# A change to a kernel

A Trainium2 kernel in Tile for eight cores. Each change is traced through the code before it is run; then its result is given, and at the end why.

## The inputs

From the reference program:

~~~python
kernel_name = 'mk_adj_resnorm_d2_adj_r2_9b1f3f'
~~~

The reference program's inputs, by name, type and shape, before any split over the cores:

~~~text
x: bfloat16 [8, 1024, 256]
adj: bfloat16 [1024, 1024]
L0_gnn_W: bfloat16 [256, 256]
L0_gnn_a: bfloat16 [512, 1]
L0_gnn_beta: bfloat16 [1]
L1_gnn_w3_w: bfloat16 [256, 512]
L1_gnn_w3_b: bfloat16 [256]
L1_gnn_u3_w: bfloat16 [256, 256]
L1_gnn_u3_b: bfloat16 [256]
L1_gnn_w4_w: bfloat16 [256, 512]
L1_gnn_w4_b: bfloat16 [256]
L1_gnn_w5_w: bfloat16 [256, 512]
L1_gnn_w5_b: bfloat16 [256]
L1_gnn_u5_w: bfloat16 [256, 256]
L1_gnn_u5_b: bfloat16 [256]
~~~

## The kernel

This version passes the check below.

~~~python
from contextlib import ExitStack
import concourse.bass as bass
import concourse.tile as tile
from concourse import mybir
from concourse.kernels.custom_comms.operand import get_peer_info
from concourse.libnrt import ArmIdentity
from concourse.masks import make_identity
F32 = mybir.dt.float32
BF = mybir.dt.bfloat16
HF = mybir.dt.float16
AF = mybir.ActivationFunctionType
OP = mybir.AluOpType
ET = mybir.EngineType
P = 128
N = 1024
D = 256
T = 8
H = 512
EPS = 1e-5
ATTENTION_ORDER = """
px.0.0 px.0.1 wx xe.0.0 wa.1.0 wa.1.1 xe.0.1 wb.0 wb.1 p2.0 wa.0.0 wa.0.1 cw px.1.0 px.1.1 ps.0 sc.0 xe.1.0 xe.1.1 p2.1 sm.0 s8.0 lh.0 s2.0 lah.0 s8.1 lh.1 s2.1 lah.1 ps.1 sc.1 sm.1 ph.0 hx.0 ph.1 hx.1 pt ph.2 ph.3 hx.2 ato hx.3 lk.1 w4f ms.0 w4e la.1 bet lp.1 lk.2 wm u5f nx.0 xp.0 u3f ms.1 d3f rd.0 u5e bc w5f u3e la.2 dg.0 lp.2 tA.0 nx.1 xp.1 bias lk.3 tB.0 eA.0 ms.2 eB.0 lp.3 atA.0 lk.4 nx.2 atB.0 xp.2 rd.1 m.0 la.3 dg.1 lp.4 lk.5 ms.3 tA.1 eA.1 tB.1 rd.2 x.0 la.4 xm.0 dg.2 es.0 eB.1 nx.3 atA.1 lp.5 bn.0 ag.0 la.5 ve.0 rs.0 atB.1 tA.2 xp.3 lk.6 m.1 rd.3 no.0 xm.1 eA.2 tB.2 x.1 dg.3 atA.2 eB.2 lp.6 ms.4 nx.4 es.1 w5e bn.1 ag.1 d3e atB.2 ve.1 m.2 rs.1 tA.3 ms.5 fa.0.0 eA.3 th.0 fa.0.1 tB.3 x.2 kh.0 xm.2 xp.4 nx.5 es.2 no.1 atA.3 la.6 bn.2 eB.3 rd.4 th.1 ag.2 ve.2 dg.4 xp.5 rs.2 kh.1 atB.3 m.3 xm.3 x.3 tA.4 ms.6 rd.5 nx.6 tB.4 no.2 eA.4 eB.4 lk.7 fa.1.0 dg.5 fa.1.1 es.3 bn.3 la.7 atA.4 atB.4 ag.3 xp.6 tA.5 m.4 lp.7 tB.5 ms.7 x.4 eA.5 fa.2.1 ve.3 rs.3 xm.4 rd.6 nx.7 no.3 fa.2.0 es.4 eB.5 bn.4 xp.7 atA.5 dg.6 atB.5 m.5 tA.6 eA.6 ag.4 tB.6 fa.3.0 ve.4 rd.7 rs.4 no.4 fa.3.1 dg.7 x.5 xm.5 eB.6 tA.7 es.5 bn.5 eA.7 atA.6 ag.5 ve.5 atB.6 th.2 m.6 x.6 rs.5 kh.2 th.3 fa.4.1 tB.7 no.5 xt.6 u.6 eB.7 kh.3 bn.6 atA.7 atB.7 xx.7 ag.6 th.4 fa.5.1 ve.6 fa.4.0 rs.6 va.7 kh.4 ub.7 no.6 th.5 fa.5.0 bn.7 th.6 ag.7 u3c.1 kh.5 kh.6 ve.7 rs.7 no.7 fa.6.1 fa.6.0 th.7 fa.7.0 tb fa.7.1 eaD.0 eaD.1 u3c.0 eaA.0 eaA.1 kh.7
"""
ELU_PE = []
FOLDS = {"w5": lambda nc: nc.scalar.copy, "u5": lambda nc: nc.scalar.copy, "d3": lambda nc: nc.scalar.copy}
XT_ACT = ((1, 0), (0, 1))
S8_ACT = (0, 1)
WARM = 5
SPLIT = 640
LAST_CHUNKS = [(0, 256, 0), (256, 256, 1), (512, 256, 2), (768, 128, 3), (896, 128, 0)]
LAST_ORDER = """
hbT.1 lo.1 lo.0 back.1 back.0 lo.2 bk.1 bk.0 hi.0 u3.0.0 la.0 hi.2 w4.0.0 u3.0.1 u3.2.0 w4.0.1 la.2 r.0.0 w4.2.0 r.0.1 u3.2.1 r.2.0
w4.2.1 d3.0.1 d3.0.0 r.2.1 z.0.1 rh.0.0 d3.2.0 d3.2.1 z.0.0 hbT.0 z.2.1 z.2.0 rh.2.0 hbT.2 rh.0.1 hb.4.0 w5.0.1 rh.2.1 zh.0 u5.0.1
zp.0 w5.0.0 zh.2 u5.0.0 hv.0.1 hv.0.0 zm.0.1 zm.0.0 w5.2.1 ad.0.1 u5.2.1 ad.0.0 hv.2.1 hi.1 tot.0 w5.2.0 zm.2.1 u5.2.0 bn.1 ag.1
hbT.3 u3.1.0 la.1 hv.2.0 w4.1.0 bn.0 r.1.0 zp.2 ag.0 u3.1.1 zm.2.0 w4.1.1 ve.1 ad.2.0 r.1.1 ad.2.1 rh.1.1 rs.1 ve.0 lo.3 rh.1.0
tot.2 nb.1 rs.0 og.1 bn.5 sd.1 d3.1.1 d3.1.0 bn.4 ag.5 z.1.1 ve.5 hi.3 w5.1.0 z.1.0 la.3 rs.5 u5.1.0 og.0 w5.1.1 u5.1.1 sd.0 hi.4
nb.5 u3.4.0 hv.1.0 ag.4 hv.1.1 u3.3.0 zh.1 ve.4 zp.1 u3.3.1 zm.1.0 ad.1.0 rs.4 la.4 w4.3.0 w4.3.1 og.5 zm.1.1 u3.4.1 ad.1.1 w4.4.0
r.3.1 r.3.0 tot.1 w4.4.1 w5.4.0 r.4.0 og.4 bn.2 r.4.1 w5.3.0 rh.3.0 d3.3.0 d3.3.1 ag.2 z.3.1 z.3.0 sd.5 w5.3.1 bn.3 rh.4.1 w5.4.1
rh.4.0 d3.4.1 d3.4.0 rh.3.1 sd.4 ve.2 z.4.1 u5.4.1 u5.4.0 z.4.0 rs.2 ag.3 ve.3 zh.3 rs.3 base.4 nb.3 hv.4.1 og.2 zh.4 u5.3.0 hv.4.0
zm.4.1 u5.3.1 neg.4 hv.3.0 zm.4.0 sd.2 tot.4 zp.3 hv.3.1 zm.3.0 zm.3.1 ad.3.0 og.3 ad.3.1 tot.3 bn.7 ag.7 sd.3 ve.7 rs.7 bn.6 ag.6
ve.6 rs.6 og.7 og.6 sd.7 sd.6
"""
def input_shard_spec():
    return {"x": (("core_a", "core_b", "hbm"), None, None)}
def kernel(tc, ins, outs):
    nc = tc.nc
    x = ins["x"][0]
    adj = ins["adj"]
    out = outs[0]
    groups = [list(range(8))]
    with (
        tc.sbuf_pool(name="const", bufs=1) as cst,
        tc.sbuf_pool(name="state", bufs=1) as st,
        tc.sbuf_pool(name="work", bufs=2) as wk,
        tc.sbuf_pool(name="att", bufs=3) as at,
        tc.sbuf_pool(name="small", bufs=6) as sm,
        tc.psum_pool(name="psb", bufs=2) as psB,
        tc.psum_pool(name="psa", bufs=1) as psA,
        tc.manual_schedule(engines={ET.PE, ET.DVE, ET.Activation, ET.Pool, ET.SP}),
        ExitStack() as stack,
    ):
        x_nat = cst.tile([P, T, D], BF, name="x_nat")
        xr = x.rearrange("(t p) d -> p t d", p=P)
        w_nat = cst.tile([P, 2, D], BF, name="w_nat")
        arow = cst.tile([P, 512], BF, name="arow")
        ga = ins["L0_gnn_a"].rearrange("f o -> o f")
        nc.sync.dma_start(out=x_nat[:, 0:4], in_=xr[:, 0:4])
        nc.sync.dma_start(out=w_nat[:], in_=ins["L0_gnn_W"].rearrange("(k p) f -> p k f", p=P))
        for a in (1, 0):
            nc.sync.dma_start(out=arow[:, a * D:(a + 1) * D], in_=ga[:, a * D:(a + 1) * D].broadcast_to([P, D]))
        nc.sync.dma_start(out=x_nat[:, 4:8], in_=xr[:, 4:8])
        adj_nat = [cst.tile([P, N], BF, name=f"adj{t}") for t in range(T)]
        nc.sync.dma_start(out=adj_nat[0][:], in_=adj[0:P, :])
        beta = cst.tile([P, 1], BF, name="beta")
        nc.sync.dma_start(out=beta[:], in_=ins["L0_gnn_beta"].rearrange("(o f) -> o f", o=1).broadcast_to([P, 1]))
        pid = nc.sync.partition_id()
        adj_own = cst.tile([P, N], BF, name="adj_own")
        nc.sync.dma_start(out=adj_own[:], in_=adj[bass.ds(pid * P, P), :])
        wraw = {}
        for nm, w in (("L1_gnn_w4_w", 512), ("L1_gnn_u3_w", 256), ("L1_gnn_w5_w", 512), ("L1_gnn_u5_w", 256), ("L1_gnn_w3_w", 512)):
            wraw[nm] = cst.tile([P, 2, w], BF, name="raw_" + nm)
        def load_adj(*ts):
            for t in ts:
                nc.sync.dma_start(out=adj_nat[t][:], in_=adj[t * P:(t + 1) * P, :])
        def load_w(*nms):
            for nm in nms:
                nc.sync.dma_start(out=wraw[nm][:], in_=ins[nm].rearrange("(o p) i -> p o i", p=P))
        load_adj(1)
        load_w("L1_gnn_w4_w", "L1_gnn_u3_w")
        load_adj(2)
        load_w("L1_gnn_w5_w", "L1_gnn_u5_w", "L1_gnn_w3_w")
        load_adj(3, 4, 5, 6, 7)
        braw = cst.tile([P, 5, 2], BF, name="braw")
        for k, nm in enumerate(("L1_gnn_w3_b", "L1_gnn_u3_b", "L1_gnn_w4_b", "L1_gnn_w5_b", "L1_gnn_u5_b")):
            nc.sync.dma_start(out=braw[:, k, :], in_=ins[nm].rearrange("(o p) -> p o", p=P))
        ident = cst.tile([P, P], BF, name="ident")
        make_identity(nc, ident[:])
        warm = cst.tile([P, H], BF, name="warm")
        nc.vector.memset(warm[:], 0.0)
        nhalf = cst.tile([P, 4], F32, name="nhalf")
        nc.vector.memset(nhalf[:], -0.5)
        nident = cst.tile([P, P], BF, name="nident")
        nc.vector.tensor_scalar(nident[:], ident[:], -1.0, None, OP.mult)
        betaf = cst.tile([P, 1], F32, name="betaf")
        sig = cst.tile([P, 1], F32, name="sig")
        dgb = cst.tile([P, P], BF, name="dgb")
        bias_r = cst.tile([P, 2], F32, name="bias_r")
        bias_z = cst.tile([P, 2], F32, name="bias_z")
        bias_h = cst.tile([P, 2], F32, name="bias_h")
        adjT_own = cst.tile([P, T, P], BF, name="adjT_own")
        adjT = cst.tile([P, T, T, P], BF, name="adjT")
        wT = {k: cst.tile([P, 2, D], BF, name="wT_" + k) for k in ("w4", "u3", "d3", "w5", "u5")}
        xT = cst.tile([P, 2, N], BF, name="xT")
        hext = cst.tile([P, T, D], BF, name="hext")
        s1 = [cst.tile([P, 4], F32, name=f"s1{c}") for c in range(2)]
        s1_02 = [cst.tile([P, 4], F32, name=f"s1_02{c}") for c in range(2)]
        s2b08 = cst.tile([P, N], HF, name="s2b08")
        s2b02 = cst.tile([P, N], HF, name="s2b02")
        hN = [st.tile([P, T, D], BF, name=f"hN{s}") for s in range(3)]
        hT = [st.tile([P, 2, N], BF, name=f"hT{s}") for s in range(3)]
        every = [st.tile([P, 8, D], BF, name=f"every{t}") for t in range(T)]
        wp = psB.tile([P, H], F32, tag="hp", name="wp")
        for q in range(WARM):
            nc.tensor.matmul(wp[:], warm[:, 0:P], warm[:], start=True, stop=True)
        wa = [cst.tile([P, 2], F32, name=f"wa{a}") for a in range(2)]
        wa1 = cst.tile([P, 2], BF, name="wa1")
        wa2b = [cst.tile([P, P], BF, name=f"wa2b{k}") for k in range(2)]
        pxs, p2s, s1p, es = {}, {}, {}, {}
        def half_cols(c):
            return slice(c * H, (c + 1) * H)
        def w_times_a(a, k):
            scr = wk.tile([P, D], F32, name="scr")
            nc.vector.tensor_tensor_reduce(scr[:], w_nat[:, k, :], arow[:, a * D:(a + 1) * D], 1.0, 0.0, OP.mult, OP.add, wa[a][:, k:k + 1])
        def spread_wa(k):
            nc.vector.tensor_copy(wa2b[k][:], wa[1][:, k:k + 1].broadcast_to([P, P]))
        def keep_wa1():
            nc.vector.tensor_copy(wa1[:], wa[0][:])
        def turn_x(c, k):
            px = pxs[c, k] = psB.tile([P, H], BF, tag=("tr", "hp")[c], name="px")
            for q in range(4):
                nc.tensor.transpose(px[:, q * P:(q + 1) * P], x_nat[:, 4 * c + q, k * P:(k + 1) * P], ident[:])
        def keep_x(c, k):
            (nc.scalar.copy if XT_ACT[c][k] else nc.vector.tensor_copy)(xT[:, k, half_cols(c)], pxs[c, k][:])
        def sum2(c):
            p2s[c] = psA.tile([P, H], F32, tag=f"acc{c}0", name="p2")
            for k in range(2):
                nc.tensor.matmul(p2s[c][:], wa2b[k][:], xT[:, k, half_cols(c)], start=k == 0, stop=k == 1)
        def sum1(c):
            s1p[c] = psA.tile([P, 4], F32, tag=f"acc{c}1", name="ps1")
            for t in range(4):
                for k in range(2):
                    nc.tensor.matmul(s1p[c][:, t:t + 1], xT[:, k, (4 * c + t) * P:(4 * c + t + 1) * P], wa1[:, k:k + 1], start=k == 0, stop=k == 1)
        def keep_s1(c):
            nc.vector.tensor_copy(s1[c][:], s1p[c][:])
        def fifth_s1(c):
            nc.vector.tensor_scalar(s1_02[c][:], s1[c][:], 0.2, None, OP.mult)
        def keep_08(c):
            if S8_ACT[c]:
                nc.scalar.mul(s2b08[:, half_cols(c)], p2s[c][:], 0.8)
            else:
                nc.vector.tensor_scalar(s2b08[:, half_cols(c)], p2s[c][:], 0.8, None, OP.mult)
        def keep_02(c):
            nc.vector.tensor_scalar(s2b02[:, half_cols(c)], s2b08[:, half_cols(c)], 0.25, None, OP.mult)
        def lh(c):
            if not c:
                es[0] = at.tile([P, N], HF, name="lk")
            nc.vector.tensor_scalar(es[0][:, half_cols(c)], s2b08[:, half_cols(c)], s1[0][:, 0:1], s1_02[0][:, 0:1], OP.add, OP.max)
        def lah(c):
            nc.vector.tensor_tensor(es[0][:, half_cols(c)], es[0][:, half_cols(c)], s2b02[:, half_cols(c)], OP.add)
        def warm_one():
            wp = psB.tile([P, H], F32, tag="hp", name="wp")
            nc.tensor.matmul(wp[:], warm[:, 0:P], warm[:], start=True, stop=True)
        xw = {}
        def x_times_w(i):
            xw[i] = psA.tile([P, 2, D], F32, tag=("acc01", "acc11", "acc00", "acc10")[i], name="ph")
            for q in range(2):
                for k in range(2):
                    nc.tensor.matmul(xw[i][:, q, :], xT[:, k, (2 * i + q) * P:(2 * i + q + 1) * P], w_nat[:, k, :], start=k == 0, stop=k == 1)
        def keep_xw(i):
            nc.scalar.copy(hext[:, 2 * i:2 * i + 2, :], xw[i][:])
        own = {}
        def turn_adj():
            own["pt"] = psB.tile([P, T, P], BF, tag="tr", name="pt")
            for mt in range(T):
                nc.tensor.transpose(own["pt"][:, mt, :], adj_own[:, mt * P:(mt + 1) * P], ident[:])
        def keep_adj():
            nc.scalar.copy(adjT_own[:], own["pt"][:])
        agc = ExitStack()
        adj_cc = agc.enter_context(tc.collective(replica_groups=groups, shared_outs=[adjT[:]], sems=1))
        def send_adj():
            own["inc"] = adj_cc.remote_dma_broadcast_einops(adjT[:], adjT_own[:], remote_sem=adj_cc.sems[0], repeat="R p t n -> S p R t n")
        def await_adj():
            adj_cc.wait_inc(adj_cc.sems[0], own["inc"], acquire=[adjT[:]])
            agc.close()
        spec = {
            "w4": [("L1_gnn_w4_w", 0, 1), ("L1_gnn_w4_w", 1, 1)],
            "u3": [("L1_gnn_u3_w", 0, 1)],
            "w5": [("L1_gnn_w5_w", 0, 1), ("L1_gnn_w5_w", 1, 1)],
            "u5": [("L1_gnn_u5_w", 0, 1)],
            "d3": [("L1_gnn_w3_w", 0, 1), ("L1_gnn_w3_w", 1, 1), ("L1_gnn_w4_w", 0, -1), ("L1_gnn_w4_w", 1, -1)],
        }
        folded = {}
        def weights(key, slot):
            pw = (psB if slot in ("tr", "hp") else psA).tile([P, 2, D], F32, tag=slot, name="pw")
            terms = spec[key]
            for ik in range(2):
                for o in range(2):
                    for q, (nm, half, sg) in enumerate(terms):
                        nc.tensor.matmul(pw[:, ik, o * P:(o + 1) * P], wraw[nm][:, o, half * D + ik * P:half * D + (ik + 1) * P],
                                         ident[:] if sg > 0 else nident[:], start=q == 0, stop=q == len(terms) - 1)
            folded[key] = pw
        def keep_weights(key, copy):
            copy(wT[key][:], folded.pop(key)[:])
        pes, dens, rdens, dgs, ptrs, peTs, hps, parts, lns, pht = ({} for _ in range(10))
        def lk(t):
            es[t] = at.tile([P, N], HF, name="lk")
            nc.vector.tensor_scalar(es[t][:], s2b08[:], s1[t // 4][:, t % 4:t % 4 + 1], s1_02[t // 4][:, t % 4:t % 4 + 1], OP.add, OP.max)
        def la(t):
            nc.vector.tensor_tensor(es[t][:, 0:SPLIT], es[t][:, 0:SPLIT], s2b02[:, 0:SPLIT], OP.add)
        def lp(t):
            nc.gpsimd.tensor_tensor(es[t][:, SPLIT:N], es[t][:, SPLIT:N], s2b02[:, SPLIT:N], OP.add)
        def ms(t):
            e = at.tile([P, N], F32, name="e", bufs=2)
            mx = sm.tile([P, 1], F32, name="mx")
            nc.vector.tensor_tensor_reduce(e[:], es[t][:], adj_nat[t][:], 1.0, -3.0e38, OP.mult, OP.max, mx[:])
            es[t] = (e, mx)
        def nx(t):
            nmx = sm.tile([P, 1], F32, name="nmx")
            nc.gpsimd.tensor_scalar(nmx[:], es[t][1][:], -1.0, None, OP.mult)
            es[t] = (es[t][0], nmx)
        def xp(t):
            pes[t] = at.tile([P, N], BF, name="pe")
            dens[t] = sm.tile([P, 1], F32, name="den")
            nc.scalar.activation(pes[t][:], es[t][0][:], AF.Exp, bias=es[t][1][:], accum_out=dens[t][:])
        def rd(t):
            rdens[t] = sm.tile([P, 1], F32, name="rden")
            nc.vector.reciprocal(rdens[t][:], dens[t][:])
        def dg(t):
            dgs[t] = at.tile([P, P], BF, name="dg")
            nc.vector.tensor_scalar(dgs[t][:], ident[:], rdens[t][:], None, OP.mult)
        def turn(t, c):
            p = ptrs[t, c] = psB.tile([P, 4, P], F32, tag="tr", name="ptr")
            for j in range(4):
                own_block = 4 * c + j == t
                nc.tensor.matmul(p[:, j, :], pes[t][:, (4 * c + j) * P:(4 * c + j + 1) * P], dgs[t][:], start=True, stop=not own_block)
                if own_block:
                    nc.tensor.matmul(p[:, j, :], ident[:], dgb[:], start=False, stop=True)
        def keep_turn(t, c):
            if t not in peTs:
                peTs[t] = at.tile([P, T, P], BF, name="peT")
            nc.scalar.copy(peTs[t][:, 4 * c:4 * c + 4, :], ptrs[t, c][:])
        def attend(t, c):
            if not c:
                hps[t] = psB.tile([P, D], F32, tag="hp", name="hp")
            for j in range(4 * c, 4 * c + 4):
                nc.tensor.matmul(hps[t][:], peTs[t][:, j, :], hext[:, j, :], start=j == 0, stop=j == T - 1)
        def m_(t):
            m = at.tile([P, D], BF, name="m")
            nc.scalar.activation(m[:], hps[t][:], AF.Relu, scale=-1.0)
            parts[t] = {"m": m}
        def x_(t):
            ex = at.tile([P, D], BF, name="ex")
            nc.scalar.activation(ex[:], parts[t]["m"][:], AF.Exp, scale=-1.0)
            parts[t]["ex"] = ex
        def xx(t):
            ex = at.tile([P, D], BF, name="ex")
            nc.scalar.activation(ex[:], hps[t][:], AF.Exp)
            parts[t] = {"ex": ex}
        def xt(t):
            xt = at.tile([P, D], BF, name="xm")
            nc.gpsimd.tensor_tensor(xt[:], parts[t]["ex"][:], x_nat[:, t, :], OP.add)
            parts[t]["xt"] = xt
        def u_(t):
            u = at.tile([P, D], F32, name="u")
            nc.vector.scalar_tensor_tensor(u[:], hps[t][:], 0.0, parts[t]["xt"][:], OP.max, OP.add)
            hps[t] = u
        def va(t):
            parts[t]["va"] = at.tile([P, D], F32, name="va")
            nc.vector.scalar_tensor_tensor(parts[t]["va"][:], hps[t][:], 0.0, x_nat[:, t, :], OP.max, OP.add)
        def ub(t):
            u = at.tile([P, D], F32, name="u")
            nc.vector.scalar_tensor_tensor(u[:], parts[t]["ex"][:], 1.0, parts[t]["va"][:], OP.min, OP.add)
            hps[t] = u
        def xm(t):
            xm = at.tile([P, D], BF, name="xm")
            nc.gpsimd.tensor_tensor(xm[:], x_nat[:, t, :], parts[t]["m"][:], OP.add)
            parts[t]["xm"] = xm
        def es_(t):
            p = parts[t]
            add = [p["m"][:], p["ex"][:], x_nat[:, t, :]] if t in ELU_PE else [p["xm"][:], p["ex"][:]]
            for q, a in enumerate(add):
                nc.tensor.matmul(hps[t][:], ident[:], a, start=False, stop=q == len(add) - 1, skip_group_check=True)
        def bn0(t):
            lns[t] = sm.tile([P, 6], F32, name="bn")
            nc.vector.bn_stats(lns[t][:], hps[t][:])
        def ag0(t):
            ag = sm.tile([P, 2], F32, name="ag")
            nc.vector.bn_aggr(ag[:], lns[t][:])
            lns[t] = {"ag": ag}
        def ve0(t):
            lns[t]["ve"] = sm.tile([P, 1], F32, name="ve")
            nc.gpsimd.tensor_scalar(lns[t]["ve"][:], lns[t]["ag"][:, 1:2], EPS, None, OP.add)
        def rs0(t):
            lns[t]["rs"] = sm.tile([P, 1], F32, name="rs")
            nc.gpsimd.tensor_tensor(lns[t]["rs"][:], lns[t]["ve"][:], nhalf[:, 0:1], OP.pow)
        def nb0(t):
            lns[t]["nb"] = sm.tile([P, 1], F32, name="nb")
            nc.gpsimd.tensor_scalar(lns[t]["nb"][:], lns[t]["ag"][:, 0:1], lns[t]["rs"][:], -1.0, OP.mult, OP.mult)
        def no(t):
            ln = lns[t]
            if "nb" in ln:
                nc.scalar.activation(hN[0][:, t, :], hps[t][:], AF.Identity, bias=ln["nb"][:], scale=ln["rs"][:])
            else:
                nc.vector.tensor_scalar(hN[0][:, t, :], hps[t][:], ln["ag"][:, 0:1], ln["rs"][:], OP.subtract, OP.mult)
        def th(t):
            pht[t] = psB.tile([P, 2, P], BF, tag="tr", name="phT")
            for k in range(2):
                nc.tensor.transpose(pht[t][:, k, :], hN[0][:, t, k * P:(k + 1) * P], ident[:])
        def kh(t):
            nc.vector.tensor_copy(hT[0][:, :, t * P:(t + 1) * P], pht[t][:])
        acc = []
        def fa(t, c):
            if "acc" not in own:
                own["acc"] = True
                await_adj()
                acc.extend(new_acc(psA))
            for k in range(2):
                adj_mm(nc, acc, hN[0], adjT, t, k, c)
        def warm_pe():
            wp = psB.tile([P, H], F32, tag="hp", name="wp")
            for q in range(4):
                nc.tensor.matmul(wp[:], warm[:, 0:P], warm[:], start=True, stop=True)
        def biases():
            nc.gpsimd.tensor_tensor(bias_z[:], braw[:, 0, :], braw[:, 1, :], OP.add)
            nc.gpsimd.tensor_tensor(bias_r[:], braw[:, 2, :], braw[:, 1, :], OP.add)
            nc.gpsimd.tensor_tensor(bias_h[:], braw[:, 3, :], braw[:, 4, :], OP.add)
        def beta_diag():
            nc.gpsimd.tensor_copy(betaf[:], beta[:])
            nc.gpsimd.tensor_scalar(dgb[:], ident[:], betaf[:], None, OP.mult)
        fs = [slice(f * P, (f + 1) * P) for f in range(2)]
        class Chunk:
            def __init__(self, s, n0, w, a=None):
                self.s, self.n0, self.w, self.a = s, n0, w, a
                self.ns = slice(n0, n0 + w)
                self.nt, self.t0 = w // P, n0 // P
                self.pr = [None, None]
            def tiles(self, nm):
                w = self.w
                return [psB.tile([P, w], F32, tag=("tr", "hp")[f], name=f"{nm}{f}")[:] for f in range(2)]
            def mm(self, dst, key, src, start, stop, f):
                for k in range(2):
                    nc.tensor.matmul(dst[f], wT[key][:, k, fs[f]], src[k], start=start and k == 0, stop=stop and k == 1, skip_group_check=True)
            def u3(self):
                for f in range(2):
                    self.u3_half(f)
            def u3_half(self, f):
                self.h = [hT[self.s][:, k, self.ns] for k in range(2)]
                self.pr[f] = psB.tile([P, self.w], F32, tag=("tr", "hp")[f], name=f"pr{f}")[:]
                self.mm(self.pr, "u3", self.h, True, False, f)
            def reset(self):
                self.reset_r()
                self.reset_h()
            def reset_r(self):
                w = self.w
                self.r, self.z, self.rh, self.hv, self.zh = (wk.tile([P, 2, H], BF, tag=nm, name=nm)[:, :, 0:w] for nm in ("r", "z", "rh", "hv", "zh"))
                for f in range(2):
                    self.mm(self.pr, "w4", self.a, False, True, f)
                    nc.scalar.activation(self.r[:, f, :], self.pr[f], AF.Sigmoid, bias=bias_r[:, f:f + 1])
                    nc.vector.tensor_tensor(self.rh[:, f, :], self.r[:, f, :], self.h[f], OP.mult)
            def reset_h(self):
                self.ph = self.tiles("ph")
                for f in range(2):
                    self.mm(self.ph, "w5", self.a, True, False, f)
            def update(self):
                self.gates()
                hfull = hT[self.s][:, :, self.ns]
                nc.vector.tensor_tensor(self.zh, self.z, hfull, OP.mult)
                nc.vector.tensor_tensor(self.zh, hfull, self.zh, OP.subtract)
            def gates(self):
                for f in range(2):
                    self.mm(self.pr, "d3", self.a, False, True, f)
                    nc.scalar.activation(self.z[:, f, :], self.pr[f], AF.Sigmoid, bias=bias_z[:, f:f + 1])
            def candidate(self):
                for f in range(2):
                    self.mm(self.ph, "u5", [self.rh[:, k, :] for k in range(2)], False, True, f)
                    nc.scalar.activation(self.hv[:, f, :], self.ph[f], AF.Tanh, bias=bias_h[:, f:f + 1])
            def new_h(self):
                self.candidate()
                self.hn = hT[self.s + 1][:, :, self.ns]
                for f in range(2):
                    nc.vector.tensor_tensor(self.hv[:, f, :], self.z[:, f, :], self.hv[:, f, :], OP.mult)
                    nc.vector.tensor_tensor(self.hn[:, f, :], self.hv[:, f, :], self.zh[:, f, :], OP.add)
            def last_h(self):
                self.candidate()
                self.hn = hT[self.s + 1][:, :, self.ns]
                part = lambda x, f: x[:, f, :]
                for f in range(2):
                    nc.vector.tensor_tensor(part(self.zh, f), part(self.z, f), self.h[f], OP.mult)
                    (nc.vector if f else nc.gpsimd).tensor_tensor(part(self.zh, f), self.h[f], part(self.zh, f), OP.subtract)
                for f in range(2):
                    nc.vector.tensor_tensor(part(self.hv, f), part(self.z, f), part(self.hv, f), OP.mult)
                for f in range(2):
                    nc.vector.tensor_tensor(part(self.hn, f), part(self.hv, f), part(self.zh, f), OP.add)
            def back(self, pool, tag):
                pn = pool.tile([P, self.nt, D], BF, tag=tag, name="pn")
                for k in range(2):
                    for q in range(self.nt):
                        nc.tensor.transpose(pn[:, q, k * P:(k + 1) * P], self.hn[:, k, q * P:(q + 1) * P], ident[:])
                nc.vector.tensor_copy(hN[self.s + 1][:, self.t0:self.t0 + self.nt, :], pn[:])
        def new_aT():
            return [[wk.tile([P, H], BF, tag=f"aT{k}{c}", name=f"aT{k}{c}") for c in range(2)] for k in range(2)]
        aT = new_aT()
        c0 = Chunk(0, 0, H)
        att_ops = {
            "pt": turn_adj, "ato": keep_adj, "bc": send_adj, "wm": warm_pe, "bias": biases, "bet": beta_diag, "px": turn_x, "xe": keep_x, "wa": w_times_a, "wb": spread_wa, "cw": keep_wa1, "p2": sum2, "ps": sum1, "sc": keep_s1, "sm": fifth_s1, "s8": keep_08, "s2": keep_02,
            "lh": lh, "lah": lah, "wx": warm_one, "xx": xx, "xt": xt, "u": u_, "va": va, "ub": ub, "ph": x_times_w, "hx": keep_xw,
            "lk": lk, "la": la, "lp": lp, "ms": ms, "nx": nx, "xp": xp, "rd": rd, "dg": dg, "m": m_, "x": x_, "xm": xm, "es": es_, "bn": bn0, "ag": ag0,
            "ve": ve0, "rs": rs0, "nb": nb0, "no": no, "th": th, "kh": kh, "fa": fa,
            "tA": lambda t: turn(t, 0), "tB": lambda t: turn(t, 1), "eA": lambda t: keep_turn(t, 0), "eB": lambda t: keep_turn(t, 1),
            "atA": lambda t: attend(t, 0), "atB": lambda t: attend(t, 1),
            "w4f": lambda: weights("w4", "tr"), "u3f": lambda: weights("u3", "hp"), "w5f": lambda: weights("w5", "acc01"),
            "u5f": lambda: weights("u5", "acc11"), "d3f": lambda: weights("d3", "acc00"),
            "w4e": lambda: keep_weights("w4", nc.scalar.copy), "u3e": lambda: keep_weights("u3", nc.scalar.copy),
            "w5e": lambda: keep_weights("w5", FOLDS["w5"](nc)), "u5e": lambda: keep_weights("u5", FOLDS["u5"](nc)), "d3e": lambda: keep_weights("d3", FOLDS["d3"](nc)),
            "eaA": lambda c: nc.scalar.copy(aT[0][c][:], acc[0][c][:]), "eaD": lambda c: nc.vector.tensor_copy(aT[1][c][:], acc[1][c][:]),
            "tb": lambda: nc.scalar.activation(sig[:], nhalf[:, 0:1], AF.Sigmoid), "u3c": c0.u3_half,
        }
        for op in ATTENTION_ORDER.split():
            nm, *at_ = op.split(".")
            att_ops[nm](*(int(q) for q in at_))
        for s in range(2):
            if s:
                c0 = Chunk(s, 0, H)
                c0.u3()
            c1 = Chunk(s, H, H)
            c0.a, c1.a = ([aT[k][c][:] for k in range(2)] for c in range(2))
            c0.reset()
            c0.update()
            c0.new_h()
            c1.u3()
            c1.reset()
            c0.back(psA, "acc10")
            if s:
                c1.gates()
                c1.last_h()
            else:
                c1.update()
                c1.new_h()
            if s == 0:
                acc = new_acc(psA)
                for t in range(3):
                    for k in range(2):
                        for c in range(2):
                            adj_mm(nc, acc, hN[1], adjT, t, k, c)
                c1.back(psB, "tr")
                for k in range(2):
                    for c in range(2):
                        adj_mm(nc, acc, hN[1], adjT, 3, k, c)
                aT = new_aT()
                for c in range(2):
                    for t in range(4, 8):
                        for k in range(2):
                            adj_mm(nc, acc, hN[1], adjT, t, k, c)
                    evac(nc, aT, acc, c)
        cc = stack.enter_context(tc.collective(replica_groups=groups, shared_outs=[e[:, 1:8] for e in every], sems=T + 1))
        halves = lambda t: t[:].rearrange("p t d -> p (t d)").rearrange("p (k n) -> p k n", k=2)
        hbT, aT = halves(x_nat), halves(hext)
        hb = st.tile([P, 3, D], BF, name="hb")
        two = [adj_nat[2 * q:2 * q + 2] for q in range(4)]
        la, bk, lnorm, ogs = {}, {}, {}, {}
        class Cols:
            def __init__(self, n0, w, slot):
                self.n0, self.w, self.slot, self.j, self.nt, self.t0 = n0, w, slot, n0 // 256, w // P, n0 // P
                self.ns = ns = slice(n0, n0 + w)
                self.ls = slice(n0 % 256, n0 % 256 + w)
                self.a = [aT[:, k, ns] for k in range(2)]
                self.h = [hT[2][:, k, ns] for k in range(2)]
                self.r, self.z, self.rh, self.hv = ([two[q][f][:, ns] for f in range(2)] for q in range(4))
                self.zh = [xT[:, f, ns] for f in range(2)]
                self.psum = {}
            def bank(self, nm, f):
                p = self.psum
                if (nm, f) not in p:
                    if self.w > P:
                        p[nm, f] = psB.tile([P, self.w], F32, tag=("tr", "hp")[f], name=nm)[:]
                    else:
                        t = psB.tile([P, 2, self.w], F32, tag={"pr": "tr", "ph": "hp"}[nm], name=nm)
                        p[nm, 0], p[nm, 1] = t[:, 0, :], t[:, 1, :]
                        p[nm] = f
                return p[nm, f]
            def mm(self, nm, key, src, f, first=False, last=False):
                dst = self.bank(nm, f)
                for k in range(2):
                    nc.tensor.matmul(dst, wT[key][:, k, fs[f]], src[k], start=first and k == 0 and self.psum.get(nm, f) == f, stop=last and k == 1, skip_group_check=True)
            def hi(self):
                last_adj(self.j, range(4, 8), self.ns, self.ls)
            def la(self):
                nc.scalar.copy(aT[:, :, self.ns], la[self.j][:, :, self.ls])
            def u3(self, f):
                self.mm("pr", "u3", self.h, f, first=True)
            def w4(self, f):
                self.mm("pr", "w4", self.a, f, last=True)
            def r_(self, f):
                nc.scalar.activation(self.r[f], self.bank("pr", f), AF.Sigmoid, bias=bias_r[:, f:f + 1])
            def rh_(self, f):
                nc.vector.tensor_tensor(self.rh[f], self.r[f], self.h[f], OP.mult)
            def w5(self, f):
                self.mm("ph", "w5", self.a, f, first=True)
            def d3(self, f):
                self.mm("pr", "d3", self.a, f, last=True)
            def z_(self, f):
                nc.scalar.activation(self.z[f], self.bank("pr", f), AF.Sigmoid, bias=bias_z[:, f:f + 1])
            def u5(self, f):
                self.mm("ph", "u5", self.rh, f, last=True)
            def hv_(self, f):
                nc.scalar.activation(self.hv[f], self.bank("ph", f), AF.Tanh, bias=bias_h[:, f:f + 1])
            def hbT(self):
                nc.gpsimd.tensor_tensor(hbT[:, :, self.ns], hT[0][:, :, self.ns], hT[2][:, :, self.ns], OP.add)
            def hb(self, q):
                t = self.t0 + q
                nc.gpsimd.tensor_tensor(hb[:, t - 5, :], hN[0][:, t, :], hN[2][:, t, :], OP.add)
            def zh_(self):
                z = [two[1][f][:, self.ns] for f in range(2)]
                for f in range(2):
                    nc.vector.tensor_tensor(self.zh[f], z[f], self.h[f], OP.mult)
            def zp(self):
                zh = xT[:, :, self.ns]
                nc.vector.tensor_tensor(zh, hbT[:, :, self.ns], zh, OP.subtract)
            def zm(self, f):
                nc.vector.tensor_tensor(self.hv[f], self.z[f], self.hv[f], OP.mult)
            def ad(self, f):
                nc.vector.tensor_tensor(self.zh[f], self.zh[f], self.hv[f], OP.add)
                self.turned = self.zh
            def rows(self):
                self.pn = psA.tile([P, self.nt, D], F32, tag=slots[self.slot], name="pnl")
            def base(self):
                self.rows()
                for q in range(self.nt):
                    nc.tensor.matmul(self.pn[:, q, :], ident[:], hb[:, self.t0 + q - 5, :], start=q == 0, stop=False, skip_group_check=True)
                self.turned = self.hv
            def turn(self, src, by, alone):
                for q in range(self.nt):
                    for k in range(2):
                        nc.tensor.matmul(self.pn[:, q, k * P:(k + 1) * P], src[k][:, q * P:(q + 1) * P], by[:], start=alone, stop=k == 1, skip_group_check=True)
            def neg(self):
                self.turn(self.zh, nident, False)
            def tot(self):
                alone = self.turned is self.zh
                if alone:
                    self.rows()
                self.turn(self.turned, ident, alone)
                for q in range(self.nt):
                    lnorm[self.t0 + q] = {"pn": self.pn[:, q, :]}
        chunks = [Cols(*c) for c in LAST_CHUNKS]
        def last_adj(j, ts, ns, ls):
            if j not in la:
                la[j] = psA.tile([P, 2, 256], F32, tag=slots[j], name="la")
            for k in range(2):
                for t in ts:
                    nc.tensor.matmul(la[j][:, k, ls], hN[2][:, t, k * P:(k + 1) * P], adjT[:, ns.start // P:ns.stop // P, t, :],
                                     start=t == 0 and k == 0, stop=t == T - 1, skip_group_check=True)
        def back(i):
            bk[i] = psB.tile([P, 2, D], BF, tag=("tr", "hp")[i], name="bk")
            for q in range(2):
                for k in range(2):
                    nc.tensor.transpose(bk[i][:, q, k * P:(k + 1) * P], hT[2][:, k, (4 + 2 * i + q) * P:(5 + 2 * i + q) * P], ident[:])
        def keep_back(i):
            (nc.scalar.copy if i else nc.vector.tensor_copy)(hN[2][:, 4 + 2 * i:6 + 2 * i, :], bk[i][:])
        def bn(t):
            b = sm.tile([P, 6], F32, name="bnl")
            nc.vector.bn_stats(b[:], lnorm[t]["pn"])
            lnorm[t]["bn"] = b
        def ag(t):
            lnorm[t]["ag"] = sm.tile([P, 1, 2], F32, name="agl")
            nc.vector.bn_aggr(lnorm[t]["ag"][:, 0, :], lnorm[t]["bn"][:])
        def ve(t):
            lnorm[t]["ve"] = sm.tile([P, 1], F32, name="vel")
            nc.gpsimd.tensor_scalar(lnorm[t]["ve"][:], lnorm[t]["ag"][:, 0, 1:2], EPS, None, OP.add)
        def rs(t):
            lnorm[t]["rs"] = sm.tile([P, 1], F32, name="rsl")
            nc.gpsimd.tensor_tensor(lnorm[t]["rs"][:], lnorm[t]["ve"][:], nhalf[:, 0:1], OP.pow)
        def nb(t):
            lnorm[t]["nb"] = sm.tile([P, 1], F32, name="nbl")
            nc.gpsimd.tensor_scalar(lnorm[t]["nb"][:], lnorm[t]["ag"][:, 0, 0:1], lnorm[t]["rs"][:], -1.0, OP.mult, OP.mult)
        def og(t):
            ln = lnorm[t]
            ogs[t] = every[t][:, 0, :]
            if "nb" in ln:
                nc.scalar.activation(ogs[t], ln["pn"], AF.Identity, bias=ln["nb"][:], scale=ln["rs"][:])
            else:
                nc.vector.tensor_scalar(ogs[t], ln["pn"], ln["ag"][:, 0, 0:1], ln["rs"][:], OP.subtract, OP.mult)
        def sd(t):
            gather(tc, nc, cc, t, every[t])
            with tc.If(pid == 0):
                nc.sync.dma_start(out=out[:, t * P:(t + 1) * P, :].rearrange("b p d -> p b d"), in_=every[t][:])
        slots = ["acc00", "acc10", "acc01", "acc11"]
        tile_ops = {"bn": bn, "ag": ag, "ve": ve, "rs": rs, "nb": nb, "og": og, "sd": sd, "back": back, "bk": keep_back}
        for op in LAST_ORDER.split():
            nm, *at_ = op.split(".")
            at_ = [int(q) for q in at_]
            if nm == "lo":
                ns = slice(at_[0] * 256, at_[0] * 256 + 256)
                last_adj(at_[0], range(4), ns, slice(0, 256))
            elif nm in tile_ops:
                tile_ops[nm](*at_)
            else:
                c = chunks[at_[0]]
                getattr(c, nm if nm in ("hi", "la", "u3", "w4", "w5", "d3", "u5", "hbT", "hb", "zp", "zm", "ad", "base", "neg", "tot") else nm + "_")(*at_[1:])
        sends_done(tc, cc, every)
def new_acc(psA):
    return [[psA.tile([P, H], F32, tag=f"acc{k}{c}", name=f"acc{k}{c}") for c in range(2)] for k in range(2)]
def gather(tc, nc, cc, ci, ev):
    arms = [ArmIdentity(k, n=128) for k in range(128)]
    at = {a.logical: a for a in arms}
    def route(a):
        return get_peer_info(a.pa, at[a.logical - a.logical % 8].pa)
    for arm in tc.SwitchCoreId([ET.Pool], n=128):
        rank = arm.logical % 8
        if rank:
            to = route(arm)
            cc.remote_dma(ev[:, rank], ev[:, 0], remote_sem=cc.sems[ci], local_sem=cc.sems[T], pid=to.peer_pid, routing_id=to.peer_routing_id, dma_engine_mask=to.peer_dma_mask)
        else:
            total = sum(bin(route(at[arm.logical + r]).peer_dma_mask).count("1") for r in range(1, 8))
            cc.wait_entry_barrier(synchronizes=[ev[:, 1:8]])
            cc.wait_inc(cc.sems[ci], total, acquire=[ev[:, 1:8]])
def sends_done(tc, cc, every):
    arms = [ArmIdentity(k, n=128) for k in range(128)]
    at = {a.logical: a for a in arms}
    for arm in tc.SwitchCoreId([ET.Pool], n=128):
        if arm.logical % 8:
            mask = get_peer_info(arm.pa, at[arm.logical - arm.logical % 8].pa).peer_dma_mask
            cc.wait_inc(cc.sems[T], T * bin(mask).count("1"), acquire_for_writing=[e[:, 0] for e in every], block_collective=True)
def adj_mm(nc, acc, hn, adjT, t, k, c):
    nc.tensor.matmul(acc[k][c][:], hn[:, t, k * P:(k + 1) * P], adjT[:, 4 * c:4 * c + 4, t, :], start=t == 0, stop=t == T - 1)
def evac(nc, aT, acc, c):
    nc.scalar.copy(aT[0][c][:], acc[0][c][:])
    nc.vector.tensor_copy(aT[1][c][:], acc[1][c][:])
def rstd(nc, sm, srcs, ag, nhalf):
    n = len(srcs)
    bn = sm.tile([P, n, 6], F32, tag=f"bn{n}", name="bn")
    for q, src in enumerate(srcs):
        nc.vector.bn_stats(bn[:, q, :], src)
        nc.vector.bn_aggr(ag[:, q, :], bn[:, q, :])
    return rsqrt(nc, sm, ag, nhalf)
def rsqrt(nc, sm, ag, nhalf):
    n = ag.shape[1]
    ve = sm.tile([P, n], F32, tag=f"ve{n}", name="ve")
    nc.gpsimd.tensor_scalar(ve[:], ag[:, :, 1], EPS, None, OP.add)
    rs = sm.tile([P, n], F32, tag=f"rs{n}", name="rs")
    nc.gpsimd.tensor_tensor(rs[:], ve[:], nhalf[:, 0:n], OP.pow)
    return rs
~~~

## The check

Each version is built for the chip and then run in the instruction-level simulator with its race detector on. The run must end, and the outputs must be finite and agree with the reference within bounds. A version can fail by a data race, a semaphore race, a deadlock, NaN or inf, wrong values, a read of memory that it has not written, or a refusal by the build. The simulator fills memory that was never written with NaN and refuses most reads of bytes that still belong to an earlier tile. Tile gives a tile its slot at its first write; tiles of one tag take their slots in the order in which the code first writes them, while other ready work may be reordered; a deadlock over slots is found when the kernel is built.

## Change 1, to the kernel above

~~~diff
--- before.py
+++ after.py
@@ -18,7 +18,17 @@
 H = 512
 EPS = 1e-5
 ATTENTION_ORDER = """
-px.0.0 px.0.1 wx xe.0.0 wa.1.0 wa.1.1 xe.0.1 wb.0 wb.1 p2.0 wa.0.0 wa.0.1 cw px.1.0 px.1.1 ps.0 sc.0 xe.1.0 xe.1.1 p2.1 sm.0 s8.0 lh.0 s2.0 lah.0 s8.1 lh.1 s2.1 lah.1 ps.1 sc.1 sm.1 ph.0 hx.0 ph.1 hx.1 pt ph.2 ph.3 hx.2 ato hx.3 lk.1 w4f ms.0 w4e la.1 bet lp.1 lk.2 wm u5f nx.0 xp.0 u3f ms.1 d3f rd.0 u5e bc w5f u3e la.2 dg.0 lp.2 tA.0 nx.1 xp.1 bias lk.3 tB.0 eA.0 ms.2 eB.0 lp.3 atA.0 lk.4 nx.2 atB.0 xp.2 rd.1 m.0 la.3 dg.1 lp.4 lk.5 ms.3 tA.1 eA.1 tB.1 rd.2 x.0 la.4 xm.0 dg.2 es.0 eB.1 nx.3 atA.1 lp.5 bn.0 ag.0 la.5 ve.0 rs.0 atB.1 tA.2 xp.3 lk.6 m.1 rd.3 no.0 xm.1 eA.2 tB.2 x.1 dg.3 atA.2 eB.2 lp.6 ms.4 nx.4 es.1 w5e bn.1 ag.1 d3e atB.2 ve.1 m.2 rs.1 tA.3 ms.5 fa.0.0 eA.3 th.0 fa.0.1 tB.3 x.2 kh.0 xm.2 xp.4 nx.5 es.2 no.1 atA.3 la.6 bn.2 eB.3 rd.4 th.1 ag.2 ve.2 dg.4 xp.5 rs.2 kh.1 atB.3 m.3 xm.3 x.3 tA.4 ms.6 rd.5 nx.6 tB.4 no.2 eA.4 eB.4 lk.7 fa.1.0 dg.5 fa.1.1 es.3 bn.3 la.7 atA.4 atB.4 ag.3 xp.6 tA.5 m.4 lp.7 tB.5 ms.7 x.4 eA.5 fa.2.1 ve.3 rs.3 xm.4 rd.6 nx.7 no.3 fa.2.0 es.4 eB.5 bn.4 xp.7 atA.5 dg.6 atB.5 m.5 tA.6 eA.6 ag.4 tB.6 fa.3.0 ve.4 rd.7 rs.4 no.4 fa.3.1 dg.7 x.5 xm.5 eB.6 tA.7 es.5 bn.5 eA.7 atA.6 ag.5 ve.5 atB.6 th.2 m.6 x.6 rs.5 kh.2 th.3 fa.4.1 tB.7 no.5 xt.6 u.6 eB.7 kh.3 bn.6 atA.7 atB.7 xx.7 ag.6 th.4 fa.5.1 ve.6 fa.4.0 rs.6 va.7 kh.4 ub.7 no.6 th.5 fa.5.0 bn.7 th.6 ag.7 u3c.1 kh.5 kh.6 ve.7 rs.7 no.7 fa.6.1 fa.6.0 th.7 fa.7.0 tb fa.7.1 eaD.0 eaD.1 u3c.0 eaA.0 eaA.1 kh.7
+px.0.1 xe.0.1 bet wa.0.0 wa.0.1 wa.1.1 px.0.0 px.1.1 px.1.0 xe.0.0 cw wa.1.0 wb.1 wb.0 xe.1.1 xe.1.0 ps.0 p2.0 sc.0 p2.1 sm.0 ps.1 s8.0 sc.1
+s2.0 ph.0 lh.0 pt s8.1 ph.1 ph.3 lh.1 w4f ph.2 u3f s2.1 lah.0 lah.1 hx.0 ato hx.1 lk.1 ms.0 bc hx.3 w4e sm.1 w5f u5f la.1 lk.2 lp.1 hx.2 nx.0
+lp.2 ms.1 xp.0 w5e rd.0 wx la.2 nx.1 dg.0 u5e lk.3 ms.2 xp.1 rd.1 tA.0 lp.3 lk.4 dg.1 nx.2 eA.0 tB.0 la.3 u3e d3f atA.0 eB.0 lk.5 lp.4 xp.2
+ms.3 rd.2 atB.0 tA.1 m.0 eA.1 lp.5 la.4 tB.1 atA.1 x.0 dg.2 eB.1 nx.3 lk.6 xp.3 ms.4 xt.0 rd.3 atB.1 u.0 lp.6 tA.2 m.1 la.5 tB.2 bn.0 dg.3
+eA.2 nx.4 atA.2 x.1 ag.0 tA.3 eB.2 xt.1 atB.2 xp.4 ve.0 ms.5 rd.4 rs.0 tB.3 u.1 eA.3 dg.4 d3e nb.0 bn.1 nx.5 no.0 la.6 ag.1 atA.3 m.2 ve.1
+rs.1 tA.4 eB.3 lk.7 ms.6 fa.0.1 fa.0.0 x.2 th.0 atB.3 xt.2 u.2 nx.6 eA.4 xp.5 tB.4 no.1 eB.4 m.3 xp.6 bn.2 atA.4 fa.1.0 rd.5 ag.2 lp.7 ve.2
+rs.2 dg.5 nb.2 atB.4 kh.0 la.7 no.2 bias x.3 fa.1.1 xt.3 ms.7 tA.5 m.4 eA.5 tB.5 rd.6 fa.2.1 x.4 dg.6 u.3 nx.7 xt.4 bn.3 eB.5 ag.3 fa.2.0 u.4
+tA.6 ve.3 rs.3 atA.5 eA.6 th.1 bn.4 ag.4 no.3 atB.5 ve.4 atA.6 rs.4 xp.7 tB.6 xx.5 fa.3.1 nb.4 kh.1 va.5 rd.7 fa.3.0 eB.6 dg.7 tA.7 ub.5
+atB.6 eA.7 bn.5 ag.5 ve.5 tB.7 xx.6 th.2 va.6 ub.6 bn.6 no.4 eB.7 rs.5 atA.7 fa.4.0 th.3 kh.2 atB.7 th.4 fa.4.1 xx.7 ag.6 no.5 fa.5.1 ve.6
+kh.3 fa.5.0 tb u3c.1 va.7 rs.6 ub.7 bn.7 ag.7 th.5 no.6 ve.7 kh.4 fa.6.1 kh.5 rs.7 th.6 no.7 kh.6 fa.6.0 fa.7.0 eaA.0 th.7 u3c.0 eaD.0 fa.7.1
+kh.7 eaA.1 eaD.1
 """
 ELU_PE = []
 FOLDS = {"w5": lambda nc: nc.scalar.copy, "u5": lambda nc: nc.scalar.copy, "d3": lambda nc: nc.scalar.copy}
~~~

### Trace

1. The diff has one hunk, which replaces the string `ATTENTION_ORDER`. No function body changes. `wm`, all `xm.t` and all `es.t` disappear. Tiles 0–4 now go `m, x, xt, u`; tiles 5–7 go `xx, va, ub`. `nb.0`, `nb.2` and `nb.4` are new, and everything else is reordered. Tags touched are `tr`/`hp` (psB, 2 slots), `acc00..acc11` (psA, 1 slot), `lk, e, pe, dg, peT, m, ex, xm, u, va` (att) and the `small` tags.

2. Start. Does any read precede its write? `xe.0.1` follows `px.0.1`; `cw` follows `wa.0.0 wa.0.1`; `wb.1` follows `wa.1.1`, and `wb.0` follows `wa.1.0`. `ps.0 p2.0` follow `xe.0.1`, `xe.0.0`, `cw` and both `wb`. `lh.0` follows `s8.0 sc.0 sm.0` and creates `es[0]` before `lh.1`. `lah.0 lah.1` follow `s2.0 s2.1`. `sm.1` precedes `lk.4`, the first user of `s1_02[1]`. Every read finds its bytes.

3. psA has one slot per tag. acc01 holds ps.0 (read by `sc.0`), ph.0 (`hx.0`), then w5f (`w5e`). acc11 holds ps.1 (`sc.1`), ph.1 (`hx.1`), u5f (`u5e`). acc00 holds p2.0 (`s8.0`), ph.2 (`hx.2`), d3f (`d3e`). acc10 holds p2.1 (`s8.1`), ph.3 (`hx.3`). Each reader stands before the next writer, and `d3e` precedes `fa.0.1`, which creates the four accumulators.

4. `tr`, alternating two slots: px.0.1, px.0.0, pt, w4f, tA.0, tB.0, tA.1, tB.1, tA.2, tB.2, tA.3, tB.3, tA.4, th.0, tB.4, tA.5, tB.5, tA.6, th.1, tB.6, tA.7, tB.7, th.2 to th.7, u3c.0. Middle trip: tA.5 takes th.0's slot, and `kh.0` stands earlier. th.1 needs `eB.5`, also earlier; tA.7 needs `kh.1`, earlier. Last: u3c.0 needs `kh.6`, which is listed before `fa.6.0`. No release lies after its successor, so no slot cycle forms here.

5. `hp`: wp, px.1.1, px.1.0, u3f, wx, hps0 to hps7, u3c.1. hps1 takes u3f's slot after `u3e`. hps2 needs `m.0 u.0`; hps3 needs `u.1`; hps4 needs `u.2`; hps5 needs `u.3`; hps6 needs `u.4`. hps7 needs `xx.5 va.5`, and u3c.1 needs `xx.6 va.6`. All stand earlier.

6. Can att rotate? `lk.3` follows `ms.0`, and `lk.7` follows `ms.4`. With two `e` slots, `ms.2` follows `xp.0`, and `ms.7` follows `xp.5`. `xp.7` follows `tB.4`. `eA.7` follows `atB.4`. `u.3` follows `no.0`, the last reader of u.0; `u.4` follows `no.1`; `ub.5` follows `no.2`; `ub.6` follows `no.3`; `ub.7` follows `no.4`. `va` gets three tiles for three slots.

7. Does replacing `es` alter the value? The old sum was h + max(−h,0) + x + exp(min(h,0)). `u_` computes `max(h,0) + (ex + x)`, the same quantity; `ub` gives `min(exp(h),1) + max(h,0) + x`. The missing −1 is a constant that normalization removes either way. `m.t` always precedes `u.t`, which rebinds `hps[t]` to SBUF. `xt` on Pool reads only SBUF.

8. New `nb`: `nb.0` follows `rs.0` and precedes `no.0`; likewise 2 and 4. It forms −mean·rs, so Identity with scale rs gives (u−mean)·rs. Its operands are SBUF, so Pool's lack of PSUM access is respected. The tag adds a few hundred bytes at most.

9. `xx.5` on ACT and `va.5` on DVE read one bank without a data edge. The Trainium skill's PSUM page calls even two reads a collision; Tile serializes same-bank pairs on two engines. That closes it.

10. `fa`: for each c, t runs 0 to 7 in order, so start and stop fall rightly. `fa.4.0` follows `no.4`; `fa.7.0` follows `no.7`. `eaA.0` follows `fa.7.0`, and `eaA.1 eaD.1` follow `fa.7.1`. `u3c.1` reads hT columns 0–511 after `kh.3`.

11. `bc` follows `ato`; the matching wait sits at `fa.0.1`, and no send depends on a peer's wait. `bet` precedes `tA.0`; `bias` precedes the gates.

12. Weighing: the listing is a topological order of data and slot edges, which leaves no cycle. The riskiest new access is hps7 reusing hps5's bank, closed by `xx.5` and `va.5` standing before `atA.7`. A pass is forecast.

Verdict before the run: it passes the check (chance of passing: 92 in 100).

### Result

The version deadlocked.

~~~text
concourse.bass_interp.DeadlockException: Deadlock detected!
Tile wa1_217 (needed by I-257, InstTensorCopy from kernel.py::146) is waiting for a slot of tag 'wa1' (without tag= or offset=, a tile's tag is its name) of pool 'const' (bufs=1); all of that tag's slots are held by wa1_216.
If the tiles on a line above must be live at the same time, raise bufs= for their tag or give some of them another tag.
Core 0, ins I-259, InstCustomDveAnt from kernel.py::142 deadlocked waiting for instruction I-257, InstTensorCopy from kernel.py::146 to start in instruction I-259
Core 0, ins I-260, InstTensorCopy from kernel.py::144 deadlocked waiting for instruction I-259, InstCustomDveAnt from kernel.py::142 to start in instruction I-260
Core 0, ins I-261, InstTensorCopy from kernel.py::144 deadlocked waiting for instruction I-259, InstCustomDveAnt from kernel.py::142 to complete in instruction I-261
Core 0, ins I-261, InstTensorCopy from kernel.py::144 deadlocked waiting for instruction I-260, InstTensorCopy from kernel.py::144 to start in instruction I-261
Core 0, ins I-263, InstTensorCopy from kernel.py::152 deadlocked waiting for instruction I-261, InstTensorCopy from kernel.py::144 to start in instruction I-263
Core 0, ins I-265, InstMatmult from kernel.py::161 deadlocked waiting for instruction I-257, InstTensorCopy from kernel.py::146 to complete in instruction I-265
Core 0, ins I-266, InstMatmult from kernel.py::161 deadlocked waiting for instruction I-257, InstTensorCopy from kernel.py::146 to complete in instruction I-266
Core 0, ins I-266, InstMatmult from kernel.py::161 deadlocked waiting for instruction I-265, InstMatmult from kernel.py::161 to start in instruction I-266
Core 0, ins I-267, InstMatmult from kernel.py::161 deadlocked waiting for instruction I-266, InstM
~~~

## Trying a fix

The message names two tiles of tag `wa1` in pool `const`, which has one slot. The list `wa` uses `name=f"wa{a}"`, so `wa[1]` is named `wa1`; the bf16 tile is also declared with `name="wa1"`. `wa.1.1` first writes `wa[1]`, which is `wa1_216`. The changed order then puts `cw` before `wa.1.0 wb.1 wb.0`. Its copy, I-257 at line 146, needs `wa1_217`, whose slot is free only after `spread_wa` has read `wa[1]`. I-259 (line 142, `wa.1.0`) and the copies I-260 and I-261 (line 144) stand behind I-257 on the Vector engine. The old order ran `wb.0 wb.1` before `cw`. The message is cut at I-267. Both tiles must be live together, so the second needs its own tag; moving `cw` would only hide the clash. No other printed names clash unintentionally.

~~~diff
--- before.py
+++ after.py
@@ -133,5 +133,5 @@
             nc.tensor.matmul(wp[:], warm[:, 0:P], warm[:], start=True, stop=True)
         wa = [cst.tile([P, 2], F32, name=f"wa{a}") for a in range(2)]
-        wa1 = cst.tile([P, 2], BF, name="wa1")
+        wa1 = cst.tile([P, 2], BF, name="wa1_bf")
         wa2b = [cst.tile([P, P], BF, name=f"wa2b{k}") for k in range(2)]
         pxs, p2s, s1p, es = {}, {}, {}, {}
~~~

With its own slot, `cw` needs only `wa[0]`, written by `wa.0.0 wa.0.1`, so the Vector queue goes on to `wa.1.0` and both `wb`. The new tag costs 32 bytes per partition against a total near 202,000 of about 212,992. Recounting `tr`, `hp`, the `acc` tags, `lk`, `e`, `pe`, `dg`, `peT` and `u` finds every release before its successor. The remaining risk is a race or a rounding bound that the deadlock hid. Chance of passing: 91 in 100.

The patched version passed the check.

The run confirms that a name of its own removes the slot wait; it was not run on a chip. The patch cures the fault for the check, adds no order and keeps the whole change; `name=f"wa{a}"` is another place to mend. "Both tiles must be live together" holds only in the changed order. "moving `cw` would only hide the clash" is false: behind both `wb` entries it would also end this cycle.

## Why change 1 failed

The message states the rule that decides the case: without `tag=` or `offset=`, a tile's tag is its name. Pool `const` has `bufs=1`, and `tc.manual_schedule` fixes the order of the VectorE stream.

The passing kernel had the same shared tag. Its order, `wa.1.0 wa.1.1 ... wb.0 wb.1 ... wa.0.0 wa.0.1 cw`, protected it: every use of `wa[1]` precedes `cw`.

On a chip. The build stops while the instructions are being ordered, so no program exists and nothing reaches a chip.

The trace in hindsight. Step 1 holds the first false sentence: its list of "Tags touched" leaves out the `const` tag `wa1`, whose accesses the new listing reorders. Step 2 stopped short. It read "`cw` follows `wa.0.0 wa.0.1`; `wb.1` follows `wa.1.1`, and `wb.0` follows `wa.1.0`" and tested data edges only. Its "Every read finds its bytes" fails: `ps.0` reads the bf16 tile, and the copy that would write it never starts. Steps 3 to 6 then checked slots for `acc..`, `tr`, `hp` and the `att` tags, but none in `const`.

Expanding `f"wa{a}"` for `a = 1` and comparing it with the name in the following line would have shown the slot edge.

Step 12's "topological order of data and slot edges, which leaves no cycle" is therefore false. Recounting the `tr` and `hp` rotations in steps 4 and 5 and the slots named in step 6 finds no slot cycle, and the patched version passed with the order of those tiles unchanged. The trace named no second fault, and the run showed none.

To carry over. When a manually scheduled order is permuted, expand the name of every tile that has neither `tag=` nor `offset=` and look for equal tags within one pool. For each shared tag, count its `bufs` slots and check that no access of the tile whose slot is taken has to wait, through data, slots or an engine's order, for the first write of the tile that takes it.
